# A change to a kernel

A Trainium2 kernel in raw Bass. Each change is traced through the code before it is run; then its result is given, and at the end why.

## The inputs

The reference program's inputs, by name, type and shape:

~~~text
x: float32 [32, 32, 256]
ctx_768: float32 [32, 257, 192]
L0_xattn_Wq: float32 [256, 1024]
L0_xattn_Wk: float32 [192, 1024]
L0_xattn_Wv: float32 [192, 1024]
L0_xattn_Wo: float32 [1024, 256]
L0_xattn_bo: float32 [256]
L0_attn_W_qkv: float32 [256, 768]
L0_attn_b_qkv: float32 [768]
L0_attn_W_out: float32 [256, 256]
L0_attn_b_out: float32 [256]
L0_attn_rel_bias: float32 [513, 16]
L0_ffn_w_gate: float32 [704, 256]
L0_ffn_w_up: float32 [704, 256]
L0_ffn_w_down: float32 [256, 704]
L1_xattn_Wq: float32 [256, 256]
L1_xattn_bq: float32 [256]
L1_xattn_Wk: float32 [192, 256]
L1_xattn_bk: float32 [256]
L1_xattn_Wv: float32 [192, 256]
L1_xattn_bv: float32 [256]
L1_xattn_Wo: float32 [256, 256]
L1_xattn_bo: float32 [256]
L1_attn_Wq: float32 [256, 256]
L1_attn_Wk: float32 [256, 256]
L1_attn_Wv: float32 [256, 256]
L1_attn_gamma: float32 [1]
L1_ffn_W: float32 [256, 256]
L1_ffn_b: float32 [256]
L1_ffn_V_r: float32 [256, 32]
L1_ffn_C: float32 [256, 32]
L2_xattn_w_q: float32 [256, 1024]
L2_xattn_w_k: float32 [192, 1024]
L2_xattn_w_v: float32 [192, 1024]
L2_xattn_w_o: float32 [1024, 256]
L2_xattn_b_o: float32 [256]
L2_attn_key_w: float32 [256, 256]
L2_attn_key_b: float32 [256]
L2_attn_vq_w: float32 [512, 256]
L2_attn_out_w: float32 [256, 256]
L2_attn_out_b: float32 [256]
L2_ffn_gate_w: float32 [256, 8]
L2_ffn_gate_b: float32 [8]
L2_ffn_w1: float32 [8, 256, 1024]
L2_ffn_b1: float32 [8, 1024]
L2_ffn_w2: float32 [8, 1024, 256]
L2_ffn_b2: float32 [8, 256]
L3_xattn_ln1_g: float32 [256]
L3_xattn_ln1_b: float32 [256]
L3_xattn_ln2_g: float32 [192]
L3_xattn_ln2_b: float32 [192]
L3_xattn_Wq: float32 [256, 256]
L3_xattn_bq: float32 [256]
L3_xattn_Wk: float32 [192, 256]
L3_xattn_bk: float32 [256]
L3_xattn_Wv: float32 [192, 256]
L3_xattn_bv: float32 [256]
L3_xattn_Wo: float32 [256, 256]
L3_xattn_bo: float32 [256]
L3_attn_Wq: float32 [256, 256]
L3_attn_bq: float32 [256]
L3_attn_Wk: float32 [256, 256]
L3_attn_bk: float32 [256]
L3_attn_Wv: float32 [256, 256]
L3_attn_bv: float32 [256]
L3_attn_Wo: float32 [256, 256]
L3_attn_bo: float32 [256]
L3_ffn_Wg: float32 [256, 8]
L3_ffn_bg: float32 [8]
L3_ffn_W1: float32 [8, 256, 1024]
L3_ffn_b1: float32 [8, 1024]
L3_ffn_W2: float32 [8, 1024, 256]
L3_ffn_b2: float32 [8, 256]
~~~

## The kernel

This version passes the check below. Parts that the changes do not touch are left out, as marked.

~~~python
from contextlib import ExitStack
import numpy as np
import concourse.bass as bass
from concourse import mybir
ALU = mybir.AluOpType
ACT = mybir.ActivationFunctionType
F32 = mybir.dt.float32
F32R = mybir.dt.float32r
U32 = mybir.dt.uint32
BF16 = mybir.dt.bfloat16
F16 = mybir.dt.float16
AX = mybir.AxisListType
P = 128
# ... lines 14 to 17 left out
CD = D // P
# ... lines 19 to 46 left out
        self.banks = ctx.enter_context(nc.psum_tensor("banks", [P, 8, 512], F32))
        self.bank = [self.banks[:, i, :] for i in range(8)]
# ... lines 49 to 56 left out
        self.core, self.ctx, self.name, self.sems = core, ctx, name, []
        ctx.callback(self.end)
    def end(self):
        core, nc = self.core, self.core.nc
# ... lines 61 to 63 left out
        core.resting = [nc.alloc_semaphore(f"{self.name}_rests{k}", num=sem.num) for k, sem in enumerate(self.sems)]
# ... lines 65 to 76 left out
class Norm:
    HALVES = [range(0, TILES // 2), range(TILES // 2, TILES)]
    def __init__(self, st, twice=False, shared=False, first=False):
        self.core, self.twice, self.first = st.core, twice, first
# ... lines 81 to 97 left out
    def ready(self, eng, t):
        if t in self.by_act:
            eng.wait_ge(self.xn_act_ready, self.by_act.index(t) + 1)
        else:
            eng.wait_ge(self.xn_ready, self.by_dve.index(t) + 1)
# ... lines 103 to 106 left out
    def dve(self, dve, behind=None, work=None):
# ... lines 108 to 118 left out
        for h, half in enumerate(self.HALVES):
# ... lines 120 to 125 left out
            for t in half:
# ... lines 127 to 129 left out
                if t == behind:
# ... lines 131 to 151 left out
    def pe(self, pe, group=None):
        core = self.core
        for t in range(TILES) if group is None else self.HALVES[group]:
# ... lines 155 to 160 left out
    def act_tiles(self, act):
        for h, half in enumerate(self.HALVES):
            act.wait_ge(self.shift_ready, h + 1)
            for t in half:
                if t in self.by_act:
                    self.core.nc.scalar.activation(self.xn[:, t, :], self.core.x[:, t, :], ACT.Identity, bias=self.shift[:, t:t + 1],
                                                   scale=self.rstd[:, t:t + 1]).then_inc(self.xn_act_ready, 1)
    def act(self, act, group=None):
        core = self.core
        if self.by_act and not group:
            self.act_tiles(act)
        for g in range(TILES // 4) if group is None else [group]:
# ... lines 173 to 176 left out
class Ahead:
    def __init__(self, core, k):
        self.core, self.k = core, k
# ... lines 180 to 184 left out
        core = self.core
        core.nc.vector.bn_stats(core.ln_stats[:, t, :], core.x[:, t, :]).then_inc(core.ln_stats_done, 1)
    def moments(self, dve, h):
        core = self.core
# ... lines 189 to 192 left out
        core, of = self.core, slice(Norm.HALVES[h][0], Norm.HALVES[h][-1] + 1)
# ... lines 194 to 198 left out
        core = self.core
# ... lines 200 to 206 left out
        core = self.core
# ... lines 208 to 212 left out
    def take(self, act, h, banks, chunks=range(CD)):
        core = self.core
        act.wait_ge(core.ln_turned, self.half(h))
        for c in chunks:
# ... lines 217 to 320 left out
        self.core = core
# ... lines 322 to 337 left out
        self.core, self.KV = core, core.dram["ctx_768"].shape[1]
# ... lines 339 to 344 left out
class CrossWeights:
    def __init__(self, core, ctx, outer, name, wq, wk):
        nc = core.nc
        self.wq_dram, self.wk_dram = wq, wk
        self.wq = ctx.enter_context(nc.sbuf_tensor(f"{name}_wq", [P, CD, wq.shape[1]], F32))
        self.wk = ctx.enter_context(nc.sbuf_tensor(f"{name}_wk", [P, wq.shape[1] // P, 2 * P], F32))
        self.wq_loaded = outer.enter_context(nc.semaphore(f"{name}_wq_loaded"))
        self.wk_loaded = outer.enter_context(nc.semaphore(f"{name}_wk_loaded"))
    def queries(self, sp):
        sp.dma_start(self.wq[:, :, :], self.wq_dram.rearrange("(c p) n -> p c n", p=P)).then_inc(self.wq_loaded, 16)
    def keys(self, sp):
        sp.dma_start(self.wk[:, :, :], self.wk_dram.rearrange("(c p) f -> p c f", p=P)).then_inc(self.wk_loaded, 16)
    def sp(self, sp):
        self.queries(sp)
        self.keys(sp)
def stage_wide_attention(core, name, cross, wv, wo, bo, ln, nx, nw, cn=None, qw=None):
    nc, d, first = core.nc, core.dram, ln is None
    HEADS, GROUP, HD = 16, 4, 64
    KV, CTX = d["ctx_768"].shape[1:]
    C2 = CTX - P
    KE = KV + 1
    INNER = HEADS * HD
    QCH = INNER // P
    QM = QCH // 2
    SCALE = HD ** -0.5
    GROUPS = HEADS // GROUP
    UNITS = PER_TILE * GROUPS
    ALL = TILES * UNITS
    RING, PAIRS = 4, 3
# ... lines 374 to 382 stand in the diff
    with ExitStack() as ctx:
        st = Stage(core, ctx, name)
        if first:
            ln = Norm(st, shared=True, first=True)
        wq_s, wk_s, wq_loaded, wk_loaded = cross.wq, cross.wk, cross.wq_loaded, cross.wk_loaded
        wo_s = st.sb("wo", [P, QCH, D])
        bo_s = st.sb("bo", [P, D])
        wv1, wv2 = st.sb("wv1", [P, INNER]), st.sb("wv2", [P, INNER])
        if first:
            rawT = st.sb("rawT", [P, 2, 2, KV])
            rawN = st.sb("rawN", [P, 2, 2, CTX])
            last_row = st.sb("last_row", [P, 2, CTX])
        ctxT = st.sb("ctxT", [P, PER_TILE, 2, 2, KE], F32R)
        ctxN = st.sb("ctxN", [P, PER_TILE, 2, 3 * P], F32R)
        last = st.sb("last", [P, 2, BATCH])
        qT = st.sb("qT", [P, QCH, P])
        qk1 = [st.sb(f"qk1_{n}", [P, 2, GROUPS, PER_TILE, P], F32R) for n in ("hi", "lo")]
        qk2 = st.sb("qk2", [P, 2, GROUPS, PER_TILE, P], F32R)
        negmax = st.sb("negmax", [P, RING])
        probs = st.sb("probs", [P, RING, KV])
        probsT = [st.sb(f"probsT_{n}", [P, PAIRS, 2, 2, P], F32R) for n in ("hi", "lo")]
        psum = st.sb("psum", [P, RING])
        rsum = st.sb("rsum", [P, RING])
        oT = [st.sb(f"oT{n}", [P, GROUPS * GROUP, PER_TILE, SEQ]) for n in (1, 2)]
        aT = st.sb("aT", [P, QCH, P])
# ... lines 408 to 437 left out
        m0_filled, m1_filled, m2_filled = st.sem("m0_filled"), st.sem("m1_filled"), st.sem("m2_filled")
# ... lines 439 to 446 left out
        aT_ready, x_done = st.sem("aT_ready"), st.sem("x_done")
        banks = [b[:, :] for b in core.bank]
        SB, TB, (OB, M0, M1, M2) = banks[0:2], banks[2:4], banks[4:8]
        START = [(M0, M1), (SB[0], SB[1]), (OB, M2), (M0, M1)]
        END = TILES - 1
        END_ORDER = [(0, 0), (0, 2), (1, 0), (1, 2), (2, 0), (3, 0), (2, 2), (3, 2)]
        EARLY_OUTS = END * UNITS + 12
# ... lines 454 to 465 left out
        def unit_of(n):
            if n // UNITS == END:
                b, G = END_ORDER[n % UNITS // 2]
                return END, b, G + n % 2
# ... lines 470 to 472 left out
        def project_bank(j):
            return TB[0] if j == END else M2
# ... lines 475 to 485 left out
        def _(sp):
# ... lines 487 to 532 left out
            sp.dma_start(wv1[:], wv[0:P]).then_inc(wv_loaded, 16)
# ... lines 534 to 646 left out
        def _(pe):
            def queries(j, m, chunks):
                bank, filled = [(M0, m0_filled), (M1, m1_filled)][m]
                if j and chunks[0] == 0:
                    pe.wait_ge(qk_ready, folds(j - 1, GROUPS - 1, m) + 1)
                for k in chunks:
                    ch = m * QM + k
# ... lines 654 to 656 left out
                if chunks[-1] == QM - 1:
                    mm.then_inc(filled, 1)
            def to_context(j, g):
# ... lines 660 to 667 left out
                for k in range(GROUP):
                    for odd, bank in enumerate(fold_banks(j, g)):
# ... lines 670 to 673 left out
                        if k == GROUP - 1:
                            mm.then_inc(start_filled if bank is not M0 and bank is not M1 else [m0_filled, m1_filled][odd], 1)
            def scores(n):
# ... lines 677 to 687 left out
                part = lambda k, c: ctxT[:, b, k, c, :]
                nc.tensor.matmul(out, unit(qk1[0]), part(0, 0), start=True, stop=False)
                nc.tensor.matmul(out, unit(qk1[0]), part(1, 0), start=False, stop=False)
                nc.tensor.matmul(out, unit(qk1[1]), part(0, 0), start=False, stop=False)
                nc.tensor.matmul(out, unit(qk2), part(0, 1), start=False, stop=False)
                nc.tensor.matmul(out, unit(qk2), part(1, 1), start=False, stop=True).then_inc(scores_done, 1)
# ... lines 694 to 722 left out
                for c in range(2):
                    nc.tensor.matmul(other[:, 2 * P:4 * P], second(c), hi[:, c], start=(c == 0), stop=False)
                    mm = nc.tensor.matmul(other[:, 2 * P:4 * P], second(c), lo[:, c], start=False, stop=(c == 1))
                mm.then_inc(pv_done, 1)
            def values(j, part):
                m = part // 2
                if part == 0:
                    pe.wait_ge(wv_loaded, 48)
                    pe.wait_ge(oT_ready, EARLY_OUTS if j == END else (j + 1) * UNITS)
                    if j:
                        pe.wait_ge(x_done, j)
                elif part == 2:
                    pe.wait_ge(aT_ready, j * 2 + 1)
                    pe.wait_ge(oT_ready, (j + 1) * UNITS)
                for k in range(part % 2 * 2, part % 2 * 2 + 2):
                    for v, o in [(wv1, oT[0]), (wv2, oT[1])]:
                        for c in range(2):
                            h = (m * QM + k) * 2 + c
                            mm = nc.tensor.matmul(M2[c * HD:(c + 1) * HD, k * P:(k + 1) * P], v[:, h * HD:(h + 1) * HD],
                                                  o[:, group_of(h // 8 * 2, h % 2) * GROUP + h % 8 // 2],
                                                  start=(v is wv1), stop=(v is wv2), tile_position=(0, c * HD))
                if part % 2:
                    mm.then_inc(m2_filled, 1)
# ... lines 746 to 752 stand in the diff
                    mm.then_inc(m2_filled, 1)
            if first:
                ln.warm(pe, 7)
                ln.pe(pe, 0)
                pe.wait_ge(wq_loaded, 16)
                pe.wait_ge(ln.xnT_ready, CD)
            else:
                pe.wait_ge(wq_loaded, 16)
                ln.transposed(pe, 0)
            for m in range(2):
                queries(0, m, range(QM))
            if first:
                ln.pe(pe, 1)
                pe.wait_ge(ln.xnT_ready, 2 * CD)
            else:
                ln.turn(pe, 1, LATE)
            for g in range(GROUPS):
                to_context(0, g)
            def context_rows():
                pe.wait_ge(stat_ready, BATCH * 3)
                for k in range(3):
                    mm = nc.tensor.transpose(SB[0][0:cn.BLOCKS, k * P:(k + 1) * P], cn.stat[:, k].rearrange("p c b -> p (c b)"), core.ident[:, :])
                mm.then_inc(stat_turned, 1)
            for t in range(ALL + TURN - 1):
                j, s = divmod(t, UNITS)
                if 0 <= t - TURN < ALL:
                    turn_probs(t - TURN)
                if t < ALL:
                    scores(t)
                if j + 1 < TILES:
                    if s < 4:
                        queries(j + 1, s // 2, range(s % 2 * 2, s % 2 * 2 + 2))
                    if s in FOLD:
# ... lines 786 to 792 stand in the diff
                    probs_ctx(t - PV)
                if j == END and s == TURN_NEXT:
                    nx.turn(pe, 0, NEXT)
            turn_probs(ALL - 1)
            probs_ctx(ALL - 3)
            for part in range(2):
                values(END, part)
            probs_ctx(ALL - 1)
            project(END, range(0, QM))
            if cn:
                context_rows()
            for part in range(2, 4):
                values(END, part)
            project(END, range(QM, QCH))
        @block.scalar
        def _(act):
            def queries(j):
                act.wait_ge(m0_filled, m_fill(j, 0) + 1)
                nc.scalar.mul(qT[:, 0:QM, :].rearrange("p k n -> p (k n)"), M0, SCALE).then_inc(q0_ready, 1)
            def folded(eng, j, g, odd):
                if j == 0 and g in (1, 2):
                    eng.wait_ge(start_filled, (g - 1) * 2 + odd + 1)
                else:
                    eng.wait_ge([m0_filled, m1_filled][odd], m_fill(j, 1 + g) + 1)
# ... lines 817 to 820 left out
            def exp(n):
# ... lines 822 to 824 left out
                nc.scalar.activation(probs[:, n % RING, :], SB[n % 2][:, 0:KV], ACT.Exp, bias=negmax[:, n % RING:n % RING + 1],
# ... lines 826 to 835 left out
            def values(j, m):
                act.wait_ge(m2_filled, j * 3 + m + 1)
                nc.scalar.copy(aT[:, m * QM:(m + 1) * QM, :].rearrange("p k n -> p (k n)"), M2).then_inc(aT_ready, 1)
# ... lines 839 to 844 left out
            def last_out(k):
                act.wait_ge(pv_done, ALL // 2)
                _, b, G = unit_of(ALL - 1)
                heads = slice((G - 1) * GROUP, (G + 1) * GROUP)
                nc.scalar.activation(oT[k][:, heads, b, :], out_banks(ALL - 1)[k][:, k * 2 * P:(k + 1) * 2 * P].rearrange("p (h q) -> p h q", q=SEQ),
                                     ACT.Identity, bias=last[:, k, END * PER_TILE + b:END * PER_TILE + b + 1]).then_inc(oT_ready, 1)
            if first:
                ln.act(act, 0)
                queries(0)
                ln.act(act, 1)
            else:
                queries(0)
                ln.take(act, 1, LATE)
            for g in range(GROUPS):
                for odd in range(2):
                    fold_hi(0, g, odd)
            for t in range(ALL + TURN):
                j, s = divmod(t, UNITS)
                ahead, behind = j + 1 < TILES, j > 0
                if 0 <= t - EXP < ALL:
                    exp(t - EXP)
                if ahead and s - 1 in FOLD:
                    fold_hi(j + 1, FOLD.index(s - 1), 1)
                if 0 <= t - NORM < ALL:
                    normalise(t - NORM)
                if 0 <= t - TURN < ALL:
# ... lines 871 to 878 stand in the diff
                    i, o = divmod(t - qw.FIRST, qw.STEPS)
                    if 0 <= i < qw.PIECES and o == 0:
                        piece_parts(i)
                if j == END and s in TAKE_NEXT:
                    c = TAKE_NEXT.index(s)
                    nx.take(act, 0, NEXT, range(c, c + 1))
            values(END, 0)
            last_out(1)
            if cn:
                act.wait_ge(stat_turned, 1)
                nc.scalar.copy(stat_rows[:, :, :], SB[0][0:cn.BLOCKS, 0:3 * P].rearrange("n (k p) -> n k p", p=P)).then_inc(stat_rows_ready, 1)
            values(END, 1)
        @block.vector
        def _(dve):
            def queries(j):
                dve.wait_ge(m1_filled, m_fill(j, 0) + 1)
                nc.vector.tensor_scalar(qT[:, QM:QCH, :].rearrange("p k n -> p (k n)"), M1, SCALE, None, ALU.mult).then_inc(q1_ready, 1)
            def fold_lo(j, g, odd):
                dve.wait_ge(qk_hi_ready, folds(j, g, odd) + 1)
                at = lambda qk, r: qk[r, j % 2, group_of(g, odd)].rearrange("p b (h q) -> p b h q", q=SEQ)
                if g % 2:
                    r = slice(C2, P)
                    lo, hi = at(qk2, r), at(qk2, r)
# ... lines 902 to 925 left out
            def add(j):
                dve.wait_ge(m2_filled, j * 3 + 3)
# ... lines 928 to 988 left out
            for t in range(ALL + OUT):
                j, s = divmod(t, UNITS)
                ahead, behind = j + 1 < TILES, j > 0
                if ahead and s - 1 in FOLD:
                    fold_lo(j + 1, FOLD.index(s - 1), 0)
# ... lines 994 to 997 left out
                if ahead and s - 1 in FOLD:
                    fold_lo(j + 1, FOLD.index(s - 1), 1)
# ... lines 1000 to 1007 left out
                if behind and s == UNITS - 1:
                    add(j - 1)
                if j == END:
                    if s in STATISTICS:
                        if s == STATISTICS[0]:
                            dve.wait_ge(x_done, 4)
                        nx.statistics(dve, STATISTICS.index(s))
                    elif s == MOMENTS:
                        nx.moments(dve, 0)
                    elif s in ROWS:
                        nx.row(dve, ROWS.index(s))
# ... lines 1019 to 1030 left out
            add(END)
class ClippedWeights:
    def __init__(self, core, ctx, outer, wq, wk, bq, bk):
        nc, self.core, self.d = core.nc, core, core.dram
# ... lines 1035 to 1047 left out
        C2 = self.wk_dram.shape[0] - P
        sp.dma_start(self.wk[:, 0, :], self.wk_dram[0:P]).then_inc(self.wk_loaded, 16)
        for k in range(2):
            sp.dma_start(self.wk[k * C2:(k + 1) * C2, 1, :], self.wk_dram[P:P + C2]).then_inc(self.wk_loaded, 16)
        sp.dma_start(self.bk[:, :], self.bk_dram).then_inc(self.wk_loaded, 16)
        sp.dma_start(self.wq[:, :, :], self.wq_dram.rearrange("(c p) n -> p c n", p=P)).then_inc(self.wq_loaded, 16)
        sp.dma_start(self.bq[:, :], self.bq_dram).then_inc(self.wq_loaded, 16)
        sp.dma_start(self.own[:, :], self.d["head_of"]).then_inc(self.own_loaded, 16)
        for n in range(PER_TILE):
            self.load_T(sp, n)
def stage_clipped_attention(core, name, kw, wv, wo, bo, bv, clamp, ln, nx, nw, lw):
    nc, d = core.nc, core.dram
    HEADS, GROUP, HD = 16, 4, 16
    KV, CTX = d["ctx_768"].shape[1:]
    C2 = CTX - P
    KE = KV + 1
    HPC = P // HD
    STRIP = 32
    SHARE = STRIP // HD
    SCALE = HD ** -0.5
    GROUPS = HEADS // GROUP
    UNITS = PER_TILE * GROUPS
    ALL = TILES * UNITS
# ... lines 1071 to 1077 stand in the diff
    with ExitStack() as ctx:
        st = Stage(core, ctx, name)
        wq_s, wk_s, bq_s, bk_s, own, ctxT = kw.wq, kw.wk, kw.bq, kw.bk, kw.own, kw.ctxT
        wq_loaded, wk_loaded, own_loaded, T_loaded = kw.wq_loaded, kw.wk_loaded, kw.own_loaded, kw.T_loaded
        wo_s = st.sb("wo", [P, CD, D])
        bo_s = st.sb("bo", [P, D])
        wk_hi, wk1_lo = st.sb("wk_hi", [P, 2, D], F32R), st.sb("wk1_lo", [P, D], F32R)
        wv1, wv2 = st.sb("wv1", [P, HEADS, STRIP]), st.sb("wv2", [P, HEADS, STRIP])
        bv_s = st.sb("bv", [P, CD])
        bq_now = st.sb("bq_now", [P, CD])
        unread = st.sb("unread", [P, 1])
        ctxN = st.sb("ctxN", [P, PER_TILE, 2, 3 * P], F32R)
        last = st.sb("last", [P, 2, BATCH])
        kT = st.sb("kT", [P, 2, CD, 2, KE], F32R)
        qs = st.sb("qs", [P, 2, CD, P])
        q_hi, q_lo = st.sb("q_hi", [P, CD, P], F32R), st.sb("q_lo", [P, 2, CD, P])
        q_blocks = st.sb("q_blocks", [P, 2, CD, 2, PER_TILE, HPC * SEQ], F32R)
        clamped = st.sb("clamped", [P, 2, KV])
        negmax = st.sb("negmax", [P, RING])
        probs = st.sb("probs", [P, RING, KV])
        probsT = [st.sb(f"probsT_{n}", [P, PAIRS, 2, 2, P], F32R) for n in ("hi", "lo")]
        psum = st.sb("psum", [P, RING])
        rsum = st.sb("rsum", [P, RING])
        oT = [st.sb(f"oT{n}", [P, HEADS, PER_TILE, SEQ]) for n in (1, 2)]
        aT = st.sb("aT", [P, CD, P])
# ... lines 1103 to 1110 left out
        m2_filled = st.sem("m2_filled")
# ... lines 1112 to 1116 left out
        aT_ready, x_done = st.sem("aT_ready"), st.sem("x_done")
        banks = [b[:, :] for b in core.bank]
        SB, TB, (OB, QB, KB, M2) = banks[0:2], banks[2:4], banks[4:8]
        block = ctx.enter_context(nc.Block())
        END = TILES - 1
        END_ORDER = [(0, 0), (0, 2), (1, 0), (1, 2), (2, 0), (3, 0), (2, 2), (3, 2)]
        EARLY_OUTS = END * UNITS + 12
        LATE, NEXT = (TB[0], TB[1]), (QB, KB)
        def unit_of(n):
            if n // UNITS == END:
                b, G = END_ORDER[n % UNITS // 2]
                return END, b, G + n % 2
# ... lines 1129 to 1131 left out
        def project_bank(j):
            return TB[0] if j == END else M2
        def key_step(t):
            return (t // GROUPS + 1, t % GROUPS // 2) if t % 2 == 0 and t // GROUPS + 1 < BATCH else None
        def spread_queries(eng, j, i):
            b, c, part = i // 4, i // 2 % 2, i % 2
            q = (q_lo if part else qs)[:, j % 2, c:c + 1, b * SEQ:(b + 1) * SEQ].broadcast_to([P, HPC, SEQ])
            of = own[:, :].rearrange("p (h a) -> p h a", a=1).broadcast_to([P, HPC, SEQ])
            to = q_blocks[:, j % 2, c, part, b].rearrange("p (h q) -> p h q", q=SEQ)
            return eng.tensor_tensor(to, q, of, ALU.mult)
        @block.sync
        def _(sp):
# ... lines 1144 to 1150 left out
            sp.dma_start(wv1[:, :, :], wv[0:P]).then_inc(wv_loaded, 16)
            for k in range(2):
                sp.dma_start(wv2[k * C2:(k + 1) * C2], wv[P:CTX]).then_inc(wv_loaded, 16)
            sp.dma_start(bv_s[:, :], bv).then_inc(wv_loaded, 16)
# ... lines 1155 to 1162 left out
        def _(pool):
# ... lines 1164 to 1178 left out
            for t in range(ALL + NORM):
# ... lines 1180 to 1184 left out
                if t == END * UNITS + MOMENTS + 1:
# ... lines 1186 to 1202 left out
        def _(pe):
# ... lines 1204 to 1226 left out
            def scores(n):
# ... lines 1228 to 1237 left out
                hi, lo = [q_blocks[:, j % 2, c, part, b, G % 2 * P:(G % 2 + 1) * P] for part in range(2)]
                k_hi, k_lo = [kT[:, b % 2, c, part, :] for part in range(2)]
# ... lines 1240 to 1256 left out
                elif 3 <= n < ALL - 3:
                    pe.wait_ge(oT_ready, n - 1)
                elif n < 3:
                    pe.wait_ge(nw.qk_ready, 1)
                if n == ALL - 3:
                    nx.transposed(pe, 0)
                front, other = out_banks(n)
                if G == 1:
                    pe.wait_ge(N_loaded[b], (j + 1) * 16)
                hi, lo = [x[:, n // 2 % PAIRS] for x in probsT]
                first_hi, second, first_lo = [lambda c, k=k: ctxN[:, b, c, k * P:(k + 1) * P] for k in range(3)]
                for c in range(2):
                    nc.tensor.matmul(front[:, 0:2 * P], first_hi(c), hi[:, c], start=(c == 0), stop=False)
                    nc.tensor.matmul(front[:, 0:2 * P], first_hi(c), lo[:, c], start=False, stop=False)
                    nc.tensor.matmul(front[:, 0:2 * P], first_lo(c), hi[:, c], start=False, stop=(c == 1))
                for c in range(2):
                    nc.tensor.matmul(other[:, 2 * P:4 * P], second(c), hi[:, c], start=(c == 0), stop=False)
                    mm = nc.tensor.matmul(other[:, 2 * P:4 * P], second(c), lo[:, c], start=False, stop=(c == 1))
                mm.then_inc(pv_done, 1)
            def values(j, m):
                if m == 0:
                    pe.wait_ge(wv_loaded, 64)
                    pe.wait_ge(oT_ready, EARLY_OUTS if j == END else (j + 1) * UNITS)
# ... lines 1280 to 1292 stand in the diff
                pe.wait_ge(wo_loaded, 16)
                pe.wait_ge(aT_ready, j * 2 + chunks[-1] + 1)
                for c in chunks:
                    mm = nc.tensor.matmul(project_bank(j)[:, 0:D], aT[:, c, :], wo_s[:, c, :], start=(c == 0), stop=(c == CD - 1))
                if chunks[-1] == CD - 1:
                    mm.then_inc(m2_filled, 1)
            ln.transposed(pe, 0)
            queries(0)
            nw.product(pe, OB)
            for c in range(CD):
                keys(0, c)
            core.keep_busy(16, 7)
            for t in range(ALL + TURN - 1):
                j, s = divmod(t, UNITS)
                if 0 <= t - TURN < ALL:
                    turn_probs(t - TURN)
                if t < ALL:
                    scores(t)
                    if key_step(t):
                        keys(*key_step(t))
# ... lines 1313 to 1320 stand in the diff
                    probs_ctx(t - PV)
                if t == TURN_LATE:
                    ln.turn(pe, 1, LATE)
                if t == END * UNITS + TURN_NEXT:
                    pe.wait_ge(qs_ready, TILES * CD)
                    pe.wait_ge(k_ready, BATCH * CD)
                    nx.turn(pe, 0, NEXT)
            turn_probs(ALL - 1)
            probs_ctx(ALL - 3)
            values(END, 0)
            probs_ctx(ALL - 1)
            project(END, range(0, 1))
            values(END, 1)
            project(END, range(1, CD))
        @block.scalar
        def _(act):
            def queries(j):
                act.wait_ge(q_done, j + 1)
                if j >= 2:
                    act.wait_ge(blocks_ready, (j - 1) * BLOCKS - FIRST)
                if j == 2:
                    act.wait_ge(first_blocks, FIRST)
                for c in range(CD):
                    nc.scalar.activation(qs[:, j % 2, c, :], QB[:, c * P:(c + 1) * P], ACT.Identity, bias=bq_now[:, c:c + 1],
                                         scale=SCALE).then_inc(qs_ready, 1)
            def key_hi(n, c):
                act.wait_ge(k_done, n * CD + c + 1)
                nc.scalar.activation(kT[:, n % 2, c, 0, :], KB[:, 0:KE], ACT.Identity, bias=bk_s[:, c:c + 1]).then_inc(k_hi_ready, 1)
            def exp(n):
                act.wait_ge(negmax_ready, n + 1)
                if n >= RING:
                    act.wait_ge(turned, n - RING + 1)
                nc.scalar.activation(probs[:, n % RING, :], clamped[:, n % 2, :], ACT.Exp, bias=negmax[:, n % RING:n % RING + 1],
                                     accum_out=psum[:, n % RING:n % RING + 1]).then_inc(probs_ready, 1)
            def probsT_hi(n):
                act.wait_ge(turned, n + 1)
                if n >= 2 * PAIRS:
                    act.wait_ge(pv_done, n // 2 - PAIRS + 1)
                nc.scalar.copy(probsT[0][:, n // 2 % PAIRS, :, n % 2, :], TB[n % 2][:, 0:2 * P].rearrange("p (c n) -> p c n", c=2)).then_inc(
                    probsT_hi_ready, 1)
            def out(n):
                j, b, G = unit_of(n)
                heads = slice((G - 1) * GROUP, (G + 1) * GROUP)
                by_head = lambda a: a.rearrange("p (h q) -> p h q", q=SEQ)
                act.wait_ge(pv_done, n // 2 + 1)
                if n == 1:
                    act.wait_ge(last_loaded, 16)
                for k in range(1 if n == ALL - 1 else 2):
# ... lines 1369 to 1377 stand in the diff
            act.wait_ge(wq_loaded, 32)
            nc.scalar.mul(bq_now[:, :], bq_s[:, :], SCALE).then_inc(bq_ready, 1)
            act.wait_ge(bq_ready, 1)
            queries(0)
            key_hi(0, 0)
            key_hi(0, 1)
            nw.take(act, OB)
            for t in range(ALL + TURN):
                j, s = divmod(t, UNITS)
                if 0 <= t - EXP < ALL:
                    exp(t - EXP)
                if t < ALL and key_step(t):
                    key_hi(*key_step(t))
                if 0 <= t - TURN < ALL:
# ... lines 1392 to 1399 stand in the diff
                    ln.take(act, 1, LATE)
                if j == END and s in TAKE_NEXT:
                    c = TAKE_NEXT.index(s)
                    nx.take(act, 0, NEXT, range(c, c + 1))
            values(END, 0)
            out(ALL - 1)
            values(END, 1)
        @block.vector
        def _(dve):
            def key_weight_lo():
                dve.wait_ge(wk_hi_ready, 1)
                nc.vector.tensor_tensor(wk1_lo[:, :], wk_s[:, 0, :], wk_hi[:, 0, :], ALU.subtract).then_inc(wk_ready, 1)
                nc.vector.tensor_tensor(wk_hi[C2:P, 1, :], wk_s[C2:P, 1, :], wk_hi[C2:P, 1, :], ALU.subtract).then_inc(wk_ready, 1)
            def key_lo(n, c):
                dve.wait_ge(k_hi_ready, n * CD + c + 1)
                nc.vector.scalar_tensor_tensor(kT[:, n % 2, c, 1, :], KB[:, 0:KE], bk_s[:, c:c + 1], kT[:, n % 2, c, 0, :],
                                               ALU.add, ALU.subtract).then_inc(k_ready, 1)
            def largest(n):
                dve.wait_ge(scores_done, n + 1)
                if n >= 2:
                    dve.wait_ge(probs_ready, n - 1)
                nc.vector.tensor_scalar(clamped[:, n % 2, :], SB[n % 2][:, 0:KV], -clamp, clamp, ALU.max, ALU.min).then_inc(clamp_done, 1)
                dve.wait_ge(clamp_done, n + 1)
# ... lines 1423 to 1430 left out
            def add(j):
                dve.wait_ge(m2_filled, j * 3 + 3)
                nc.vector.tensor_tensor(core.x[:, j, :], core.x[:, j, :], project_bank(j)[:, 0:D], ALU.add).then_inc(x_done, 1)
            def last_out(k):
# ... lines 1435 to 1437 left out
                nc.vector.tensor_scalar(oT[k][:, heads, b, :], out_banks(ALL - 1)[k][:, k * 2 * P:(k + 1) * 2 * P].rearrange("p (h q) -> p h q", q=SEQ),
                                        last[:, k, END * PER_TILE + b:END * PER_TILE + b + 1], None, ALU.add).then_inc(oT_ready, 1)
# ... lines 1440 to 1449 left out
            for t in range(ALL + TURN):
# ... lines 1451 to 1461 left out
                if j == END:
                    if s in STATISTICS:
                        if s == STATISTICS[0]:
                            dve.wait_ge(x_done, 4)
                        nx.statistics(dve, STATISTICS.index(s))
                    elif s == MOMENTS:
                        nx.moments(dve, 0)
                    elif s in ROWS:
                        nx.row(dve, ROWS.index(s))
                if t == UNITS - 1:
                    dve.wait_ge(bo_added, TILES)
                if j and s == ADD:
                    add(j - 1)
            last_out(1)
            add(END)
# ... lines 1477 to 1501 left out
def stage_attn0(core, qw, ln, aw):
    nc, d = core.nc, core.dram
    HEADS, HD = 16, 16
# ... lines 1505 to 1510 left out
    SUM, TURN, VALUES, PV, WO, ADD = 1, 2, 1, 3, 4, 5
    with ExitStack() as ctx:
# ... lines 1513 to 1538 left out
        bank = core.bank
# ... lines 1540 to 1579 left out
        def _(pe):
# ... lines 1581 to 1618 left out
            def values(t):
                if t:
                    pe.wait_ge(v_ready, t)
                for b in range(PER_TILE):
                    for k in range(CD):
                        for h in range(GROUPS):
                            half, i = divmod(h, PAIR)
                            of = w[:, k, 2 * D + half * P:2 * D + (half + 1) * P].rearrange("p (g i e) -> p i g e", i=PAIR, e=HD)[:, i]
                            mm = nc.tensor.matmul(VB[h * SEQ:(h + 1) * SEQ, b * GW:(b + 1) * GW], core.xnT[:, k, seq_of(t, b)], of,
                                                  start=(k == 0), stop=(k == CD - 1), tile_position=(0, h * SEQ))
                mm.then_inc(v_done, 1)
# ... lines 1630 to 1660 left out
            for s in range(TILES + WO):
# ... lines 1662 to 1671 left out
                if 0 <= s - VALUES < TILES:
                    values(s - VALUES)
# ... lines 1674 to 1678 left out
        def _(act):
            def keys(n, c):
                act.wait_ge(k_done, n * CD + c + 1)
                for i in range(PAIR):
                    nc.scalar.activation(k_one[:, c, i, n * HALF:(n + 1) * HALF], KB, ACT.Identity, bias=bk[:, c, i:i + 1],
# ... lines 1684 to 1689 left out
            def values(t):
                act.wait_ge(v_done, t + 1)
                if t >= VRING:
                    act.wait_ge(pv_done, t - VRING + 1)
                for h in range(GROUPS):
                    r = slice(h * SEQ, (h + 1) * SEQ)
                    done = nc.scalar.copy(v_own[r, t % VRING, :, :, h, :].rearrange("p b g e -> p (b g) e"),
                                          VB[r, 0:PER_TILE * GW].rearrange("p (n e) -> p n e", e=HD))
                done.then_inc(v_ready, 1)
# ... lines 1699 to 1703 left out
            def out(t):
# ... lines 1705 to 1707 left out
                for c in range(CD):
                    done = nc.scalar.activation(oT[:, t % 2, c, :], OB[:, c * P:(c + 1) * P], ACT.Identity, bias=bv[:, c:c + 1])
# ... lines 1710 to 1716 left out
            for s in range(TILES + PV):
# ... lines 1718 to 1721 left out
                if 0 <= s - VALUES < TILES:
                    values(s - VALUES)
# ... lines 1724 to 1728 left out
        def _(dve):
# ... lines 1730 to 1761 left out
            for s in range(TILES + ADD):
# ... lines 1763 to 1768 left out
                if s >= ADD:
                    add(s - ADD)
# ... lines 1771 to 1792 left out
def stage_one_head(core, name, wq, wk, wv, wo, b_qkv, bo, ew=None, hw=None, ln=None, nx=None, lw=None):
    nc, d = core.nc, core.dram
    soft_theta = hw is None
    with ExitStack() as ctx:
# ... lines 1797 to 1838 left out
        bank = core.bank
        QK, VO, FOLD, OUT = bank[4], bank[5], bank[6][:, 0:2 * CD + 1], bank[6][:, D:2 * D]
        S = bank[7][:, 0:TILES * SEQ]
# ... lines 1842 to 1874 left out
        def _(pe):
# ... lines 1876 to 1881 left out
            def fold_biases():
                pe.wait_ge(wide_ready, 2)
                for c in range(CD):
                    for k in range(CD):
                        nc.tensor.matmul(FOLD[:, c:c + 1], wk_s[:, k, c * P:(c + 1) * P], b_s[:, k:k + 1], start=(k == 0), stop=(k == CD - 1))
                for c in range(CD):
                    for k in range(CD):
                        nc.tensor.matmul(FOLD[:, CD + c:CD + c + 1], wq_s[:, k, c * P:(c + 1) * P], b_s[:, CD + k:CD + k + 1],
                                         start=(k == 0), stop=(k == CD - 1))
                for k in range(CD):
                    nc.tensor.matmul(FOLD[:, 2 * CD:2 * CD + 1], bq_wide[:, k, :], b_s[:, CD + k:CD + k + 1], start=(k == 0), stop=(k == CD - 1))
# ... lines 1893 to 1949 left out
        def _(act):
            def values(t):
                act.wait_ge(v_done, t + 1)
                nc.scalar.copy(v[:, t, :], bank[4 + t % 2][:, 0:D]).then_inc(v_ready, 1)
# ... lines 1954 to 1960 left out
            if soft_theta:
# ... lines 1962 to 1965 left out
                nc.scalar.activation(th_half[:, :], S, ACT.Tanh, bias=half_b[:, 0:1], scale=0.5).then_inc(tanh_ready, 1)
                nc.scalar.activation(th_full[:, :], S, ACT.Tanh, bias=both_b[:, 0:1]).then_inc(tanh_ready, 1)
            FIRST = 2 if soft_theta else 1
            for t in range(TILES):
# ... lines 1970 to 1972 left out
                values(t)
# ... lines 1974 to 1976 left out
        def _(dve):
# ... lines 1978 to 1984 left out
            if soft_theta:
                dve.wait_ge(folded, 1)
                nc.vector.tensor_copy(key_b[:, :], FOLD[:, 0:CD]).then_inc(fold_ready, 1)
                nc.vector.tensor_copy(query_b[:, :, :], FOLD[:, CD:2 * CD].unsqueeze(2).broadcast_to([P, CD, SEQ])).then_inc(fold_ready, 1)
                nc.vector.tensor_copy(both_b[:, :], FOLD[:, 2 * CD:2 * CD + 1]).then_inc(fold_ready, 1)
                nc.vector.tensor_scalar(half_b[:, :], FOLD[:, 2 * CD:2 * CD + 1], 0.5, None, ALU.mult).then_inc(fold_ready, 1)
# ... lines 1991 to 2123 left out
        bank = [b[:, :] for b in core.bank]
# ... lines 2125 to 2327 left out
def stage_scan(core, cw, xw, sw, ln):
# ... lines 2329 to 2340 left out
    OUT = [2 * HD + o for o in (13, 15, 17, 19)]
    with ExitStack() as ctx:
# ... lines 2343 to 2375 left out
        bank = [b[:, :] for b in core.bank]
        SPREAD = [core.banks[:, k * BITS:(k + 1) * BITS, :].rearrange("p g n -> p (g n)")[:, HALF - BIT:HALF + BIT] for k in range(SLOTS)]
        SUM = bank[6:8]
# ... lines 2379 to 2416 left out
        def _(pe):
            pe.wait_ge(w_loaded, 48)
            for r, (kind, n, c) in enumerate(PROJ):
# ... lines 2420 to 2423 left out
                f = "kvq".index(kind) * D + c * P
# ... lines 2425 to 2466 left out
            for k in range(HALVES * HD + LAG):
# ... lines 2468 to 2474 left out
                if k in OUT:
                    t = OUT.index(k)
# ... lines 2477 to 2485 left out
        def _(act):
# ... lines 2487 to 2492 left out
            for r, (kind, n, c) in enumerate(PROJ):
                i, of = half_of(n, c), bank[4 + r % 4]
                act.wait_ge(proj_done, r + 1)
                if kind == "k":
                    take = nc.scalar.activation(decay[:, i, :, 1:STEP], by_seq(of), ACT.Sigmoid, bias=bk[:, c:c + 1])
# ... lines 2498 to 2510 left out
        def _(dve):
# ... lines 2512 to 2535 left out
            for k in range(HALVES * HD):
# ... lines 2537 to 2541 left out
                if k - 1 in OUT:
                    add(OUT.index(k - 1), SUM[1])
# ... lines 2544 to 2551 left out
class TopTwo:
    LOWEST = -1e30
    def __init__(self, st, experts, wg, bg, logits):
        self.core, self.E, self.wg_dram, self.bg_dram, self.logits = st.core, experts, wg, bg, logits[:, 0:TILES * experts]
# ... lines 2556 to 2560 left out
        self.index = st.sb("gate_index", [P, 2, TILES])
# ... lines 2562 to 2583 left out
        core, nc, E = self.core, self.core.nc, self.E
# ... lines 2585 to 2591 left out
    def rank(self, pe, out, count=None):
# ... lines 2593 to 2599 left out
        if count is not None:
# ... lines 2601 to 2606 left out
    def dve(self, dve, step):
# ... lines 2608 to 2615 left out
        for k, left in enumerate([self.of, self.left]):
# ... lines 2617 to 2619 left out
            step(nc.vector.tensor_reduce(self.index[:, k, :], self.equal[:, :, :], AX.X, ALU.max))
            step(nc.vector.tensor_tensor(self.picked[:, k, :, :], by_expert(self.falling[:, :]), by_token(self.index[:, k, :]), ALU.is_equal))
# ... lines 2622 to 2635 left out
class Rows:
    def __init__(self, core, outer, name, experts, spare, sums=None):
        nc = core.nc
        self.core, self.E, self.SPARE = core, experts, spare
        self.x = nc.dram_tensor(f"{name}_rows", (TOKENS + spare, D + experts), F32, kind="Internal").ap()
        self.sum = sums if sums is not None else nc.dram_tensor(f"{name}_sum", (TOKENS + spare, D), F32, kind="Internal").ap()
# ... lines 2642 to 2649 left out
        core = self.core
# ... lines 2651 to 2661 left out
        self.core, self.d = core, d
# ... lines 2663 to 2685 left out
def stage_moe_capacity(core, cw):
# ... lines 2687 to 2690 left out
    BLOCKS, PICKS = E * PARTS, TOP * TILES
    with ExitStack() as ctx:
# ... lines 2693 to 2695 left out
        bank = [b[:, :] for b in core.bank]
        UP, XT, YT, YO = bank[0:4], bank[4], bank[5], bank[6]
# ... lines 2698 to 2706 left out
        ranks, part, own = st.sb("ranks", [P, PICKS]), st.sb("part", [P, PICKS]), st.sb("own", [P, PICKS])
# ... lines 2708 to 2844 left out
        def _(act):
# ... lines 2846 to 2854 left out
            def relu(n):
                if n >= 2:
                    act.wait_ge(down_done, n - 1)
                for f in range(FCH):
                    act.wait_ge(up_done, n * FCH + f + 1)
                    nc.scalar.activation(hT[:, n % 2, f, :], UP[f % 4][:, 0:CAPACITY], ACT.Relu, bias=b1[:, n, f:f + 1]).then_inc(hT_ready, 1)
# ... lines 2861 to 2865 left out
        def _(dve):
# ... lines 2867 to 2870 left out
            step(nc.vector.tensor_scalar(begins[:, :], gate.index[:, :, :].rearrange("p k t -> p (k t)"), float(-PARTS), float(PARTS * E), ALU.mult, ALU.add))
# ... lines 2872 to 2878 left out
            step(nc.vector.tensor_scalar(part[:, :], ranks[:, :], float(HC), None, ALU.is_gt))
            step(nc.vector.tensor_tensor(begins[:, :], begins[:, :], part[:, :], ALU.add))
            step(nc.vector.scalar_tensor_tensor(own[:, :], part[:, :], float(-HC), ranks[:, :], ALU.mult, ALU.add))
# ... lines 2882 to 2899 left out
            def results(n):
# ... lines 2901 to 2903 left out
                for c in range(CD):
                    bias = nc.vector.tensor_scalar(yT[:, n % 2, c, :], YT[:, c * CAPACITY:(c + 1) * CAPACITY], b2[:, n, c:c + 1], None, ALU.add)
                bias.then_inc(yT_ready, 1)
# ... lines 2907 to 2924 left out
        self.core, self.d = core, d
# ... lines 2926 to 2937 left out
def stage_moe(core, ew):
# ... lines 2939 to 2943 left out
    PICKS, MOST = TOP * TILES, TOKENS // P
    with ExitStack() as ctx:
        st = Stage(core, ctx, "moe")
        ln = Norm(st)
        bank = [b[:, :] for b in core.bank]
# ... lines 2949 to 2960 left out
        part, own, begins = st.sb("part", [P, PICKS]), st.sb("own", [P, PICKS]), st.sb("begins", [P, PICKS])
# ... lines 2962 to 3084 left out
        def _(act):
# ... lines 3086 to 3092 left out
            def gelu(n):
# ... lines 3094 to 3096 left out
                for f in range(FCH):
# ... lines 3098 to 3100 left out
                    nc.scalar.activation(hT[:, n % 2, f, :], H[n % 2][k][:, c * P:(c + 1) * P], ACT.Gelu,
                                         bias=b1_now[:, n % 2, f:f + 1]).then_inc(gelu_done, 1)
# ... lines 3103 to 3108 left out
        def _(dve):
# ... lines 3110 to 3134 left out
            step(nc.vector.tensor_reduce(part[:, :], fuller[:, :, :], AX.X, ALU.add))
            step(nc.vector.tensor_tensor(begins[:, :], begins[:, :], part[:, :], ALU.add))
            step(nc.vector.scalar_tensor_tensor(own[:, :], part[:, :], float(-P), ranks[:, :], ALU.mult, ALU.add))
# ... lines 3138 to 3185 left out
class ShortWeights:
    PARTS = 22
    def __init__(self, core, ctx, cn):
        self.core, self.cn = core, cn
# ... lines 3190 to 3194 left out
        self.wv1, self.wv2 = sb("wv1", [P, D]), sb("wv2", [self.C2, D])
# ... lines 3196 to 3201 left out
    def sp(self, sp):
# ... lines 3203 to 3210 left out
        sp.dma_start(self.wv1[:, :], d[p + "Wv"][0:C1, :]).then_inc(self.loaded, 16)
# ... lines 3212 to 3227 left out
def stage_xattn3(core, cn, xw):
# ... lines 3229 to 3235 left out
    with ExitStack() as ctx:
        st = Stage(core, ctx, "xattn3")
        ln = Norm(st, twice=True)
        wq, wo, wkT, wk1, wk2, wv1, wv2 = xw.wq, xw.wo, xw.wkT, xw.wk1, xw.wk2, xw.wv1, xw.wv2
# ... lines 3240 to 3252 left out
        aT = st.sb("aT", [P, 2, CD, 2 * P])
# ... lines 3254 to 3263 left out
        a_done, aT_ready = st.sem("a_done"), st.sem("aT_ready")
        y_done, x_done, bo_added = st.sem("y_done"), st.sem("x_done"), st.sem("bo_added")
        bank = [b[:, :] for b in core.bank]
# ... lines 3267 to 3311 left out
        def _(pe):
# ... lines 3313 to 3379 left out
            def values(n):
                pe.wait_ge(oT_ready, 4 * (n + 1))
                if n:
                    pe.wait_ge(aT_ready, 2 * n)
                else:
                    pe.wait_ge(qk_ready, 4)
                for j in range(CD):
                    out = A[:, j * 2 * P:(j + 1) * 2 * P]
                    nc.tensor.matmul(out, wv1[:, j * P:(j + 1) * P], oT1[:, n % 2].rearrange("p t n -> p (t n)"), start=True, stop=False)
                    mm = nc.tensor.matmul(out, wv2[:, j * P:(j + 1) * P], oT2[:, n % 2].rearrange("p t n -> p (t n)"), start=False, stop=True)
                mm.then_inc(a_done, 1)
            def project(n):
                pe.wait_ge(aT_ready, 2 * (n + 1))
                if n:
                    pe.wait_ge(x_done, n)
                for k in range(2):
                    for c in range(CD):
                        mm = nc.tensor.matmul(Y[:, k * D:(k + 1) * D], aT[:, n % 2, c, k * P:(k + 1) * P], wo[:, c, :],
# ... lines 3398 to 3407 left out
            for s in range(TILES + 5):
# ... lines 3409 to 3420 left out
                if s >= 5 and s % 2:
                    values((s - 5) // 2)
# ... lines 3423 to 3427 left out
        def _(act):
            def transposed(h):
                act.wait_ge(ln.turned, h + 1)
                for c in range(CD):
                    nc.scalar.activation(xT[:, c, h * HALF:(h + 1) * HALF], bank[2 * h + c], ACT.Identity, bias=sx[:, c:c + 1],
# ... lines 3433 to 3439 left out
            def exp(t):
# ... lines 3441 to 3443 left out
                nc.scalar.activation(probs[:, t % 2, :], scaled[:, t % 2, :], ACT.Exp, bias=negmax[:, t % 2:t % 2 + 1]).then_inc(probs_ready, 1)
            def normalise(t):
# ... lines 3446 to 3448 left out
                nc.scalar.activation(o_norm[:, t % 2, :], OB[t % 2][:, 0:CTX], ACT.Identity, bias=shift[:, t % 2:t % 2 + 1],
                                     scale=rsum[:, t % 2:t % 2 + 1]).then_inc(o_ready, 1)
            def turned_out(t):
# ... lines 3452 to 3455 left out
                nc.scalar.activation(oT1[:, n % 2, k, :], OT[:, 0:P], ACT.Identity, bias=sg1[:, 0:1], scale=sg1[:, 1:2]).then_inc(oT_ready, 1)
                nc.scalar.activation(oT2[:, n % 2, k, :], OT[0:C2, P:2 * P], ACT.Identity, bias=sg2[0:C2, 0:1],
                                     scale=sg2[0:C2, 1:2]).then_inc(oT_ready, 1)
            def values(n):
                act.wait_ge(a_done, n + 1)
                if n >= 2:
                    act.wait_ge(y_done, n - 1)
                for j in range(CD):
                    nc.scalar.activation(aT[:, n % 2, j, :], A[:, j * 2 * P:(j + 1) * 2 * P], ACT.Identity, bias=bv[:, j:j + 1]).then_inc(aT_ready, 1)
# ... lines 3465 to 3469 left out
            for s in range(TILES + 5):
# ... lines 3471 to 3476 left out
                if s >= 5 and s % 2:
                    values((s - 5) // 2)
# ... lines 3479 to 3544 left out
        core = Core(nc, ctx, dram)
        core.out, core.outer = out, ctx
# ... lines 3547 to 3579 left out
def kernel(**inputs):
# ... lines 3581 to 3603 left out
    HEADS, HD = 16, 16
# ... lines 3605 to 3628 left out
    chunks = np.concatenate([at, P + at])
    vq = data["L2_attn_vq_w_T"]
    data["L2_attn_vq_w_T"] = np.ascontiguousarray(np.concatenate([vq[:, 0:D][:, chunks], vq[:, D:]], axis=1))
    data["L2_attn_out_w_T"] = np.ascontiguousarray(data["L2_attn_out_w_T"][chunks])
# ... lines 3633 to 3660 left out
~~~

## The check

Each version is built for the chip and then run in the instruction-level simulator with its race detector on. The run must end, and the outputs must be finite and agree with the reference within bounds. A version can fail by a data race, a semaphore race, a deadlock, NaN or inf, wrong values, a read of memory that it has not written, or a refusal by the build. The simulator fills memory that was never written with NaN and refuses most reads of bytes that still belong to an earlier tile. The race detector takes semaphore waits and drains, with what follows from them, as order. Queue order serves between TensorE's matmuls and transposes, except in the row-tile case below; on another engine it does not order a compute instruction's write after an earlier compute instruction's read, whatever the distance. It also counts as data races, when nothing orders them, two engines on one PSUM bank and 32-partition quadrant, reads included; two matmuls from different row tiles of one tiling mode into one bank and quadrant; and two Pool instructions in which different Q7 cores both read or both write the same 16 partitions, the cores being counted from each operand's start partition. A wait on an engine's compute instruction covers its earlier compute instructions. Most reads of SBUF or PSUM bytes last written under another tensor's name are refused, padding included.

## Change 1, to the kernel above

~~~diff
--- before.py
+++ after.py
@@ -374,9 +374,9 @@
     EXP, NORM, TURN, PV, OUT = 1, 2, 3, 6, 6
     SPLIT = 10
     PIECES = 4
-    FOLD = (4, 10, 12, 14)
+    FOLD = (5, 10, 12, 14)
     STATISTICS, MOMENTS, ROWS, TURN_NEXT, TAKE_NEXT = (0, 1, 2, 3), 4, (7, 8, 9, 10), 12, (13, 14)
-    VALUES = (6, 7, 8, 9)
+    VALUES, TAKE_VALUES = {7: (0, 1), 9: (2, 3)}, (8, 10)
     PROJECT = {11: range(0, 3), 13: range(3, 6), 15: range(6, 8)}
     M_FILLS, M_START = 1 + GROUPS, 3
     EARLY_ROWS = 2
@@ -746,7 +746,7 @@
             def project(j, chunks):
                 if chunks[0] == 0:
                     pe.wait_ge(wo_loaded, 16)
-                pe.wait_ge(aT_ready, j * 2 + (1 if chunks[-1] < QM else 2))
+                pe.wait_ge(aT_ready, j * 2 + (1 if j == END and chunks[-1] < QM else 2))
                 for c in chunks:
                     mm = nc.tensor.matmul(project_bank(j)[:, 0:D], aT[:, c, :], wo_s[:, c, :], start=(c == 0), stop=(c == QCH - 1))
                 if chunks[-1] == QCH - 1:
@@ -786,7 +786,8 @@
                         to_context(j + 1, FOLD.index(s))
                 if j:
                     if s in VALUES:
-                        values(j - 1, VALUES.index(s))
+                        for part in VALUES[s]:
+                            values(j - 1, part)
                     if s in PROJECT:
                         project(j - 1, PROJECT[s])
                 if 0 <= t - PV < ALL and (t - PV) % 2:
@@ -871,8 +872,8 @@
                     probsT_hi(t - TURN)
                 if ahead and s == 1:
                     queries(j + 1)
-                if behind and s in (7, 9):
-                    values(j - 1, (s - 7) // 2)
+                if behind and s in TAKE_VALUES:
+                    values(j - 1, TAKE_VALUES.index(s))
                 if ahead and s in FOLD:
                     fold_hi(j + 1, FOLD.index(s), 0)
                 if qw:
@@ -1071,7 +1072,7 @@
     RING, PAIRS = 4, 3
     EXP, NORM, TURN, PV, OUT = 1, 2, 4, 6, 6
     Q_STEP, Q_TAKE, Q_SPLIT, BLOCKS_AT = 1, 2, 3, 4
-    VALUES, TAKE, PROJECT, ADD = (6, 8), (7, 9), 10, 11
+    VALUES, TAKE, PROJECT, ADD = 7, 8, 10, 11
     STATISTICS, MOMENTS, ROWS, TURN_NEXT, TAKE_NEXT = (0, 1, 2, 3), 4, (7, 8, 9, 10), 12, (13, 14)
     POWER_LATE, ROWS_LATE, TURN_LATE = 0, 1, 2
     BLOCKS, FIRST = PER_TILE * CD * 2, CD
@@ -1280,13 +1281,12 @@
                     if j:
                         pe.wait_ge(x_done, j)
                 else:
-                    pe.wait_ge(aT_ready, j * 2 + 1)
                     pe.wait_ge(oT_ready, (j + 1) * UNITS)
                 for i in range(SHARE):
                     for v, o in [(wv1, oT[0]), (wv2, oT[1])]:
                         for c in range(0, P, STRIP):
                             h = m * HPC + c // HD + i
-                            mm = nc.tensor.matmul(M2[c:c + STRIP, 0:P], v[:, h, :], o[:, h, :, :], start=(i == 0 and v is wv1),
+                            mm = nc.tensor.matmul(M2[c:c + STRIP, m * P:(m + 1) * P], v[:, h, :], o[:, h, :, :], start=(i == 0 and v is wv1),
                                                   stop=(i == SHARE - 1 and v is wv2), tile_position=(0, c))
                 mm.then_inc(m2_filled, 1)
             def project(j, chunks):
@@ -1313,8 +1313,9 @@
                 if j + 1 < TILES and s == Q_STEP:
                     queries(j + 1)
                 if j:
-                    if s in VALUES:
-                        values(j - 1, VALUES.index(s))
+                    if s == VALUES:
+                        for m in range(CD):
+                            values(j - 1, m)
                     if s == PROJECT:
                         project(j - 1, range(CD))
                 if 0 <= t - PV < ALL and (t - PV) % 2:
@@ -1369,9 +1370,9 @@
                     nc.scalar.activation(oT[k][:, heads, b, :], by_head(out_banks(n)[k][:, k * 2 * P:(k + 1) * 2 * P]), ACT.Identity,
                                          bias=last[:, k, j * PER_TILE + b:j * PER_TILE + b + 1]).then_inc(oT_ready, 1)
             def values(j, m):
-                act.wait_ge(m2_filled, j * 3 + m + 1)
+                act.wait_ge(m2_filled, j * 3 + (m + 1 if j == END else CD))
                 act.wait_ge(wv_loaded, 64)
-                nc.scalar.activation(aT[:, m, :], M2[:, 0:P], ACT.Identity, bias=bv_s[:, m:m + 1]).then_inc(aT_ready, 1)
+                nc.scalar.activation(aT[:, m, :], M2[:, m * P:(m + 1) * P], ACT.Identity, bias=bv_s[:, m:m + 1]).then_inc(aT_ready, 1)
             fetch_table(core, ACT.Exp, unread)
             act.wait_ge(wk_loaded, 64)
             nc.scalar.copy(wk_hi[:, :, :], wk_s[:, :, :]).then_inc(wk_hi_ready, 1)
@@ -1392,8 +1393,9 @@
                     probsT_hi(t - TURN)
                 if j + 1 < TILES and s == Q_TAKE:
                     queries(j + 1)
-                if j and s in TAKE:
-                    values(j - 1, TAKE.index(s))
+                if j and s == TAKE:
+                    for m in range(CD):
+                        values(j - 1, m)
                 if 0 <= t - OUT < ALL and (t - OUT) % 2:
                     out(t - OUT)
                 if t == TURN_LATE:
~~~

### Trace

1. Hunks in order.
 - Wide constants: `FOLD` begins at 5 instead of 4. `VALUES` becomes `{7: (0, 1), 9: (2, 3)}`, and `TAKE_VALUES = (8, 10)` is new.
 - Wide `project`: the wait on `aT_ready` is j*2+2 unless j is END and the chunks lie in the first half.
 - Wide PE loop: two parts of `values` per step, into M2.
 - Wide ACT loop: M2 is copied to `aT` at s=8 and s=10.
 - Clipped constants: `VALUES, TAKE` become 7, 8.
 - Clipped PE `values`: the wait on `aT_ready` is removed, and M2 columns become m*P to (m+1)*P.
 - Clipped PE loop: both m at s=7.
 - Clipped ACT `values`: the wait on `m2_filled` is j*3+CD before END, and the columns follow m.
 - Clipped ACT loop: both m at s=8.

2. Wide `FOLD`. On PE, `queries(j + 1, s // 2, ...)` fills M0 at s=0,1 and M1 at s=2,3. `to_context(j+1, 0)` now follows at s=5 and the next one stays at s=10. ACT runs `fold_hi(j+1,0,0)` at s=5 and odd=1 at s=6; DVE runs both `fold_lo` at s=6. Could DVE block ACT? DVE's first `fold_lo` needs ACT's s=5 fold. Its second needs ACT's s=6 fold, which stands behind `exp(5)`. `EXP` is 1, so that uses scores of t=5. The left-out lines that compute negmax cannot be placed exactly, but the entries at 10, 12 and 14 have the same one-step spacing between the two engines. ACT's s=5 fold needs PE's s=5 `to_context`, which needs the q copies that ACT makes at s=1 and DVE makes from M1 filled at s=3. No printed wait points backward.

3. Do M0 and M1 collide with the later fold? The folds wait on fill counts from `m_fill`, and the order of the fills (queries, then four folds) is unchanged. `fold_lo` waits `qk_hi_ready` for the same g and odd, so DVE reads M0 only after ACT has; ACT's next read is M1, another bank. The printed waits keep the order of ACT and DVE here.

4. Wide `values` on PE, with UNITS=16, taking jj=0 at t=23 (j=1, s=7). Part 0 waits `oT_ready` 16. The last pair of tile 0 is n=15: `probs_ctx(t - PV)` with PV=6 issues it at t=21, s=5, and its output step is also 21. The wait is therefore met before s=7. Parts 0 and 1 run, and part 1 raises `m2_filled` to 1. ACT at t=24 waits j*3+m+1 = 1 and copies M2, making `aT_ready` 1. PE at t=25 runs part 2, which waits `aT_ready` j*2+1 = 1, so ACT's read precedes the overwrite. Part 3 makes `m2_filled` 2, and ACT at t=26 waits 2.

5. Is `oT` overwritten while the later-starting matmuls read it? Tile 1's first pair, n=1, goes to `oT` at step 23. Its product, `probs_ctx(1)`, is issued at t=23 after parts 0 and 1 in the same loop body. An output needs that product, and `mm.then_inc(pv_done, 1)` follows parts 0 and 1 on PE; the Trainium skill's TensorE page states that matmuls start and complete in program order. Pair n=3 holds the upper head groups, read by parts 2 and 3 (h//8*2 = 2). Its product is at t=25, again after those parts. The printed order therefore closes both, provided the output waits for its own product, which `last_out` shows and the left-out `out` needs in order to read its bank.

6. Wide `project`. At t=27 (s=11) chunks 0 to 2 go to M2 after `aT_ready` 2, so ACT's second copy from M2 at t=26 has ended. ACT at s=10 has `values` ahead of `fold_hi`, and its `m2_filled` comes from PE s=9, so PE is not waiting on itself. At END the loop is over: `project(END, range(0, QM))` has chunks[-1]=3 < 4 and waits 7, which is ACT's `values(END, 0)`. Waiting for 8 there would have locked, since `values(END, 2..3)` comes later; the `j == END` term avoids that. The second half waits 8. The middle trip jj=1 gives waits 3 and 4 on `aT_ready` and 4 and 5 on `m2_filled`, with the third count from `project`, matching `add`'s j*3+3.

7. Clipped `values`, removed wait. Previously both m shared columns 0 to 127, so m=1 needed ACT's copy first. Now m=1 writes columns 128 to 255. CD must be 2, because `m2_filled` counts 3 per tile including the projection; D=256 fits one 512-word bank. Does `start` at m=1 spoil m=0? The PSUM page of the Trainium skill says that the flag clears bits and not data. The m=0 group has ended, so its sums stay readable. Each strip c is one 32-partition quadrant with its own start, and all row positions are 0, so no different row tiles meet.

8. Does ACT read M2 while PE writes the other columns of the bank? For jj=0, PE at t=23 makes `m2_filled` 1 and then 2. ACT at t=24 waits 0*3+2 for both m, so PE is finished with both. PE's next M2 write is `project` at s=10, with `chunks[-1]` = 1, waiting `aT_ready` 2: both copies have ended. jj=2 waits 8 and 6 in the same way. The next tile's m=0 waits `x_done`, so DVE's read of M2 is over.

9. The END case is sharper, since ACT waits only 9+m+1. After m=0, `m2_filled` is 10 and ACT reads M2[:, 0:128]. PE then issues `probs_ctx(ALL - 1)` into the output banks, then `project(END, range(0, 1))`, which waits `aT_ready` 3*2+0+1 = 7. That is ACT's m=0 copy. Only afterwards does `values(END, 1)` write M2. The removed wait is replaced by this one, which stands earlier in PE's queue. `project_bank(END)` is TB[0], not M2. The second copy waits 11, after which PE touches only TB[0].

10. Clipped `oT` and progress. Both m at s=7 wait `oT_ready` 16(jj+1), complete from ACT's `out` at s=5. `probs_ctx(1)` at s=7 follows both, and `out(1)` waits `pv_done` n//2+1 for it, so no head is overwritten early. The m=1 read, formerly at s=8, moved earlier, which lengthens the margin. `aT` is rewritten only after `m2_filled` of PE work issued behind the former projection. The semaphores touched are raised in their old order, with one increment each, so no wait gains a second source.

11. Weighing: every moved read and write of M2 has a printed wait or PE queue order behind it. The riskiest new access is ACT's read of M2 columns 0 to 127 at END beside PE's write of columns 128 to 255 in the same bank; `pe.wait_ge(aT_ready, j * 2 + chunks[-1] + 1)` in the preceding `project` closes it. The remaining uncertainty is the left-out DVE order around the moved fold. The forecast is a pass.

Verdict before the run: it passes the check (chance of passing: 87 in 100).

### Result

The version passed the check. It also gave the right result on a Trainium2 chip.

## Why change 1 passed

A near version failed with a data race:

~~~text
PsumBankConflict: PSUM bank conflict (core 0): PE WRITE(banks) and the earlier Activation READ(banks) both use PSUM bank 7, partitions 0-31, and nothing orders them: the earlier instruction is Activation instruction #110 and engine PE is only synchronized with Activation instructions through #108.
Prior Instruction I-4108 : ACT TensorCopy wait:S[xattn0_m2_filled]>=2 out=[dt.float32@xattn0_aT_set+512:[[1024, 128], [1, 512]]] in=[dt.float32@banks_set+3584:[[4096, 128], [1, 512]]]  update:S[xattn0_aT_ready]++1
[cut]
~~~

From that version to this one:

~~~diff
--- before.py
+++ after.py
@@ -747,5 +747,5 @@
                 if chunks[0] == 0:
                     pe.wait_ge(wo_loaded, 16)
-                pe.wait_ge(aT_ready, j * 2 + (1 if chunks[-1] < QM else 2))
+                pe.wait_ge(aT_ready, j * 2 + (1 if j == END and chunks[-1] < QM else 2))
                 for c in chunks:
                     mm = nc.tensor.matmul(project_bank(j)[:, 0:D], aT[:, c, :], wo_s[:, c, :], start=(c == 0), stop=(c == QCH - 1))
@@ -1371,5 +1371,5 @@
                                          bias=last[:, k, j * PER_TILE + b:j * PER_TILE + b + 1]).then_inc(oT_ready, 1)
             def values(j, m):
-                act.wait_ge(m2_filled, j * 3 + m + 1)
+                act.wait_ge(m2_filled, j * 3 + (m + 1 if j == END else CD))
                 act.wait_ge(wv_loaded, 64)
                 nc.scalar.activation(aT[:, m, :], M2[:, m * P:(m + 1) * P], ACT.Identity, bias=bv_s[:, m:m + 1]).then_inc(aT_ready, 1)
~~~

The easiest place to break was `M2` in the wide stage. `TAKE_VALUES` puts ACT's second copy from `M2` at step 10, and PE starts `project` of chunks 0 to 2 into the same bank at step 11. That projection needs only the first half of `aT` as data, but it overwrites the bank the second copy reads. Before END the wait is now `j * 2 + 2`, so both copies have ended.

The near version waited for 1. Its message names PE's write and ACT's read of bank 7, the copy that waits `xattn0_m2_filled` for 2 and writes `aT` from offset 512: the second copy of tile 0. PE's instruction is likely that first `project`.

In the passing kernel the same weak wait stood, but the copy ran at step 9. PE's later waits on ACT's softmax work of step 10 likely covered it (those lines are left out).

At END `project_bank` is `TB[0]`, so the smaller wait is safe there.

The other differing line makes clipped ACT wait, before END, for `CD` fills before reading `M2`, since PE's m=1 columns share the bank. The older wait alone there was not run. The rule, one engine at a time per bank and quadrant, comes from the message and the Trainium skill's PSUM page.

The trace in hindsight. The forecast was right. Step 6 decided it, by `aT_ready` 2 before the projection into M2; step 8 closed the clipped counterpart. Steps 6 and 9 are false in their END numbers. "waits 7", "waits 8", "9+m+1", "`m2_filled` is 10", "3*2+0+1 = 7" and "waits 11" take END as 3. DVE waits `x_done` 4 at END's first step, when END-1 adds have been issued, so END is at least 5. With first halves of four tiles, TILES is likely 8 and END 7: 15, 16, 21+m+1, 22, 15 and 23. The ordering argument survives. Step 5 numbers tile 1's pairs within the tile: by `t - PV` its `probs_ctx(1)` at t=23 is `probs_ctx(17)`, and its n=3 at t=25 is 19 (step 10 counts the same way); the order it draws from them holds. Steps 2 and 5 leaned on left-out DVE and `out` lines; the pass settles both for the simulator.

To carry over. When a copy out of a PSUM bank moves later, recheck the next matmul into that bank and quadrant: its wait, or one earlier in PE's queue, must cover the copy that reads the bank, not only the data the matmul consumes.
